# A change to a kernel

A Trainium2 kernel in Tile for eight cores. Each change is traced through the code before it is run; then its result is given, and at the end why.

## The reference

~~~python
import numpy as np
import jax
import jax.numpy as jnp
def _softmax(x, axis=-1):
    return jax.nn.softmax(x, axis=axis)
def _gelu(x):
    return jax.nn.gelu(x, approximate=True)
def _silu(x):
    return jax.nn.silu(x)
def _sigmoid(x):
    return jax.nn.sigmoid(x)
def _layernorm(x, axis=-1, eps=1e-05):
    m = jnp.mean(x, axis=axis, keepdims=True)
    v = jnp.var(x, axis=axis, keepdims=True)
    return (x - m) / jnp.sqrt(v + eps)
def _scatter_add(tgt, idx, src, axis=0):
    return tgt.at[idx].add(src)
def _segment_sum(src, seg, n):
    return jax.ops.segment_sum(src, seg, n)
kernel_name = 'mk_sandwich_d1_jaxref_r8_deb0f5'
def setup_float32(seed: int=0):
    np.random.seed(seed)
    _w = jnp.asarray
    def _L0_attn_setup():
        import jax, jax.numpy as jnp
        import numpy as np
        B, S, H = (4, 512, 128)
        GAMMA = 0.96875
        def decay_mask(seq_len, gamma, dtype=jnp.float32):
            i = jnp.arange(seq_len)[:, None]
            j = jnp.arange(seq_len)[None, :]
            exp = (i - j).astype(dtype)
            return jnp.where(i >= j, jnp.power(jnp.asarray(gamma, dtype), exp), jnp.zeros((), dtype))
        key = jax.random.key(0)
        ks = jax.random.split(key, 6)
        sc = 1.0 / np.sqrt(H)
        return {'x': jax.random.normal(ks[0], (B, S, H), dtype=jnp.float32), 'Wq': jax.random.normal(ks[1], (H, H), dtype=jnp.float32) * sc, 'bq': jax.random.normal(ks[2], (H,), dtype=jnp.float32) * 0.01, 'Wk': jax.random.normal(ks[3], (H, H), dtype=jnp.float32) * sc, 'bk': jax.random.normal(ks[4], (H,), dtype=jnp.float32) * 0.01, 'Wv': jax.random.normal(ks[5], (H, H), dtype=jnp.float32) * sc}
    _L0_attn_in = _L0_attn_setup()
    def _L0_ffn_setup():
        import jax, jax.numpy as jnp
        import numpy as np
        D_IN, D_HID = (128, 512)
        def _ternary(key, shape):
            return jax.random.randint(key, shape, -1, 2).astype(jnp.float32)
        def _tlin(x, w, s):
            return jnp.einsum('bsi,oi->bso', x, w) * s
        key = jax.random.key(0)
        ks = jax.random.split(key, 12)
        inv = lambda fan: 1.0 / np.sqrt(fan).astype(np.float32)
        return {'x': jax.random.normal(ks[0], (4, 256, D_IN), dtype=jnp.float32), 'w1_w': _ternary(ks[1], (D_HID, D_IN)), 'w1_s': jax.random.uniform(ks[2], (D_HID,), dtype=jnp.float32) * inv(D_IN), 'w2_w': _ternary(ks[3], (D_HID, D_IN)), 'w2_s': jax.random.uniform(ks[4], (D_HID,), dtype=jnp.float32) * inv(D_IN), 'h1_w': _ternary(ks[5], (D_HID, D_HID)), 'h1_s': jax.random.uniform(ks[6], (D_HID,), dtype=jnp.float32) * inv(D_HID), 'h2_w': _ternary(ks[7], (D_HID, D_HID)), 'h2_s': jax.random.uniform(ks[8], (D_HID,), dtype=jnp.float32) * inv(D_HID), 'w3_w': _ternary(ks[9], (D_IN, D_HID)), 'w3_s': jax.random.uniform(ks[10], (D_IN,), dtype=jnp.float32) * inv(D_HID)}
    _L0_ffn_in = _L0_ffn_setup()
    _d = {'L0_attn_x': _L0_attn_in['x'], 'L0_attn_Wq': _L0_attn_in['Wq'], 'L0_attn_bq': _L0_attn_in['bq'], 'L0_attn_Wk': _L0_attn_in['Wk'], 'L0_attn_bk': _L0_attn_in['bk'], 'L0_attn_Wv': _L0_attn_in['Wv'], 'L0_ffn_w1_w': _L0_ffn_in['w1_w'], 'L0_ffn_w1_s': _L0_ffn_in['w1_s'], 'L0_ffn_w2_w': _L0_ffn_in['w2_w'], 'L0_ffn_w2_s': _L0_ffn_in['w2_s'], 'L0_ffn_h1_w': _L0_ffn_in['h1_w'], 'L0_ffn_h1_s': _L0_ffn_in['h1_s'], 'L0_ffn_h2_w': _L0_ffn_in['h2_w'], 'L0_ffn_h2_s': _L0_ffn_in['h2_s'], 'L0_ffn_w3_w': _L0_ffn_in['w3_w'], 'L0_ffn_w3_s': _L0_ffn_in['w3_s']}
    _x0 = _d['L0_attn_x']
    _d['L0_attn_x'] = jax.random.normal(jax.random.fold_in(jax.random.key(0), 1), (8, 1024, 128), dtype=_x0.dtype)
    del _x0
    return _d
def reference_float32(L0_attn_x, L0_attn_Wq, L0_attn_bq, L0_attn_Wk, L0_attn_bk, L0_attn_Wv, L0_ffn_w1_w, L0_ffn_w1_s, L0_ffn_w2_w, L0_ffn_w2_s, L0_ffn_h1_w, L0_ffn_h1_s, L0_ffn_h2_w, L0_ffn_h2_s, L0_ffn_w3_w, L0_ffn_w3_s):
    def _L0_attn_ref(x, Wq, bq, Wk, bk, Wv):
        import jax, jax.numpy as jnp
        import numpy as np
        B, S, H = (4, 512, 128)
        GAMMA = 0.96875
        def decay_mask(seq_len, gamma, dtype=jnp.float32):
            i = jnp.arange(seq_len)[:, None]
            j = jnp.arange(seq_len)[None, :]
            exp = (i - j).astype(dtype)
            return jnp.where(i >= j, jnp.power(jnp.asarray(gamma, dtype), exp), jnp.zeros((), dtype))
        seq_len = x.shape[1]
        q = jnp.einsum('bsh,oh->bso', x, Wq) + bq
        k = jnp.einsum('bsh,oh->bso', x, Wk) + bk
        v = jnp.einsum('bsh,oh->bso', x, Wv)
        D = decay_mask(seq_len, GAMMA, x.dtype)
        scores = jnp.einsum('bqh,bkh->bqk', q, k) * D[None]
        return jnp.einsum('bqk,bkh->bqh', scores, v)
    def _L0_ffn_ref(x, w1_w, w1_s, w2_w, w2_s, h1_w, h1_s, h2_w, h2_s, w3_w, w3_s):
        import jax, jax.numpy as jnp
        import numpy as np
        D_IN, D_HID = (128, 512)
        def _ternary(key, shape):
            return jax.random.randint(key, shape, -1, 2).astype(jnp.float32)
        def _tlin(x, w, s):
            return jnp.einsum('bsi,oi->bso', x, w) * s
        h = jax.nn.silu(_tlin(x, w1_w, w1_s)) * _tlin(x, w2_w, w2_s)
        h = jax.nn.gelu(_tlin(h, h1_w, h1_s), approximate=False)
        h = jax.nn.gelu(_tlin(h, h2_w, h2_s), approximate=False)
        return _tlin(h, w3_w, w3_s)
    x = L0_attn_x
    x = x + _layernorm(_L0_attn_ref(_layernorm(x, axis=-1), L0_attn_Wq, L0_attn_bq, L0_attn_Wk, L0_attn_bk, L0_attn_Wv), axis=-1)
    x = x + _layernorm(_L0_ffn_ref(_layernorm(x, axis=-1), L0_ffn_w1_w, L0_ffn_w1_s, L0_ffn_w2_w, L0_ffn_w2_s, L0_ffn_h1_w, L0_ffn_h1_s, L0_ffn_h2_w, L0_ffn_h2_s, L0_ffn_w3_w, L0_ffn_w3_s), axis=-1)
    return x
_drawn_inputs = setup_float32
def setup_float32(seed=0):
    import zlib
    import numpy as np
    out = dict(_drawn_inputs(seed))
    spreads = {}
    factors = {'L0_attn_bq': 6.818, 'L0_attn_bk': 8.0}
    for name, (base, spread) in spreads.items():
        noise = np.random.default_rng([zlib.crc32(name.encode()), seed]).standard_normal(out[name].shape)
        drawn = base * np.exp(spread * noise) if base else spread * noise
        out[name] = jnp.asarray(drawn.astype(out[name].dtype))
    for name, factor in factors.items():
        out[name] = (out[name] * factor).astype(out[name].dtype)
    return out
def setup_inputs():
    return {k: jnp.asarray(v).astype(jnp.bfloat16) for k, v in setup_float32(0).items()}
def reference(**inputs):
    out = reference_float32(**{k: v.astype(jnp.float32) for k, v in inputs.items()})
    return jax.tree.map(lambda v: v.astype(jnp.bfloat16), out)
~~~

## The kernel

This version passes the check below. Lines that stand in the diff are not repeated here, as marked.

~~~python
# ... lines 1 to 224 stand in the diff
~~~

## The check

Each version is built for the chip and then run in the instruction-level simulator with its race detector on. The run must end, and the outputs must be finite and agree with the reference within bounds. A version can fail by a data race, a semaphore race, a deadlock, NaN or inf, wrong values, a read of memory that it has not written, or a refusal by the build. The simulator fills memory that was never written with NaN and refuses most reads of bytes that still belong to an earlier tile. Tile gives a tile its slot at its first write; tiles of one tag take their slots in the order in which the code first writes them, while other ready work may be reordered; a deadlock over slots is found when the kernel is built.

## Change 1, to the kernel above

~~~diff
--- before.py
+++ after.py
@@ -1,224 +1,423 @@
 import numpy as np
+import ml_dtypes
 from concourse import mybir
 BF = mybir.dt.bfloat16
 F32 = mybir.dt.float32
 AF = mybir.ActivationFunctionType
 OP = mybir.AluOpType
+ET = mybir.EngineType
 GAMMA = 0.96875
 EPS = 1e-5
 def input_shard_spec():
     return {"L0_attn_x": (("core_a", "core_b", "hbm"), None, None)}
 def kernel(tc, ins, outs):
     nc = tc.nc
+    PE, ACT, DVE, POOL = nc.tensor, nc.scalar, nc.vector, nc.gpsimd
     out = outs[0]
     x_d = ins["L0_attn_x"][0]
     p = np.arange(128)
-    t = np.arange(2)
-    pos = 2 * p[:, None] + t[None, :]
+    pos = 2 * p[:, None] + np.arange(2)[None, :]
     colpos = pos.T.reshape(256)
     g = np.float64(GAMMA)
-    qdec = np.broadcast_to(g ** colpos, (128, 256))
-    mask = (g ** (-pos))[:, :, None] * (colpos[None, None, :] >= pos[:, :, None])
-    kdec = np.stack([g ** (-(256.0 * q + pos)) for q in range(4)], axis=1).reshape(128, 8)
-    ident = np.eye(128)
-    cent = np.eye(128) - 1.0 / 128.0
-    cst_np = np.concatenate([qdec, mask.reshape(128, 512), kdec], axis=1).astype(np.float32)
-    cst_d = nc.inline_tensor(cst_np, name="cst")
-    import ml_dtypes
-    idc_d = nc.inline_tensor(np.concatenate([ident, cent], axis=1).astype(ml_dtypes.bfloat16), name="idc")
+    causal = (colpos[None, None, :] >= pos[:, :, None]).reshape(128, 512)
+    idc_np = np.concatenate([np.eye(128), np.eye(128) - 1.0 / 128.0], axis=1)
+    idc_d = nc.inline_tensor(idc_np.astype(ml_dtypes.bfloat16), name="idc")
+    msk_d = nc.inline_tensor(causal.astype(ml_dtypes.bfloat16), name="msk")
+    cst_d = nc.inline_tensor(np.concatenate([g ** pos, EPS * g ** (-2.0 * pos)], axis=1).astype(np.float32), name="cst")
     with (
         tc.sbuf_pool(name="const", bufs=1) as cp,
-        tc.sbuf_pool(name="work", bufs=2) as wp,
-        tc.psum_pool(name="pmm", bufs=4) as pmm,
-        tc.psum_pool(name="ptp", bufs=2) as ptp,
+        tc.sbuf_pool(name="work", bufs=4) as wp,
+        tc.psum_pool(name="pmm", bufs=5) as pmm,
         tc.psum_pool(name="pac", bufs=1) as pac,
+        tc.manual_schedule(engines={ET.PE, ET.Activation, ET.DVE, ET.Pool}),
     ):
+        def mm():
+            return pmm.tile([128, 512], F32, name="mm")
         every = [cp.tile([128, 8, 2, 128], BF, name=f"every{q}") for q in range(4)]
+        x_sb = cp.tile([128, 8, 128], BF, name="x_sb")
+        xv = x_d.rearrange("(q p t) h -> p q t h", q=4, p=128)
+        xs = x_sb[:].rearrange("p (q t) h -> p q t h", t=2)
+        wn = cp.tile([128, 3, 128], BF, name="wn")
+        xT = [cp.tile([128, 1, 512], BF, name=f"xT{h}") for h in range(2)]
+        idc = cp.tile([128, 2, 128], BF, name="idc")
+        msk = cp.tile([128, 512], BF, name="msk")
+        cst = cp.tile([128, 4], F32, name="cst")
+        brep = cp.tile([128, 2, 128], BF, name="brep")
+        srow = cp.tile([17, 128], BF, name="srow")
+        w12T = cp.tile([128, 2, 512], BF, name="w12T")
+        hT = [cp.tile([128, 4, 512], BF, name=f"hT{i}") for i in range(2)]
+        w3n = cp.tile([128, 512], BF, name="w3n")
+        sy = nc.sync
+        sy.dma_start(out=wn[:, 0, :], in_=ins["L0_attn_Wq"][:, :])
+        POOL.dma_start(out=idc[:], in_=idc_d[:, :].rearrange("p (a b) -> p a b", a=2))
+        sy.dma_start(out=xs[:, 0:2], in_=xv[:, 0:2])
+        sy.dma_start(out=wn[:, 1, :], in_=ins["L0_attn_Wk"][:, :])
+        sy.dma_start_transpose(out=xT[0][:], in_=x_d[0:512, :])
+        POOL.dma_start(out=wn[:, 2, :], in_=ins["L0_attn_Wv"][:, :])
+        POOL.dma_start(out=brep[:, 1, :], in_=ins["L0_attn_bk"].rearrange("(o h) -> o h", o=1).broadcast_to([128, 128]))
+        POOL.dma_start(out=brep[:, 0, :], in_=ins["L0_attn_bq"].rearrange("(o h) -> o h", o=1).broadcast_to([128, 128]))
+        sy.dma_start(out=msk[:], in_=msk_d[:, :])
+        POOL.dma_start(out=cst[:], in_=cst_d[:, :])
+        sy.dma_start(out=xs[:, 2:4], in_=xv[:, 2:4])
+        sy.dma_start_transpose(out=xT[1][:], in_=x_d[512:1024, :])
+        sy.dma_start_transpose(out=w12T[:, 0:1, :], in_=ins["L0_ffn_w1_w"][:, :])
+        sy.dma_start_transpose(out=w12T[:, 1:2, :], in_=ins["L0_ffn_w2_w"][:, :])
+        for i, n in enumerate(("w1_s", "w2_s", "h1_s", "h2_s")):
+            POOL.dma_start(out=srow[4 * i:4 * i + 4, :], in_=ins["L0_ffn_" + n].rearrange("(m p) -> m p", m=4))
+        POOL.dma_start(out=srow[16:17, :], in_=ins["L0_ffn_w3_s"].rearrange("(m p) -> m p", m=1))
+        sy.dma_start_transpose(out=hT[0][:], in_=ins["L0_ffn_h1_w"][:, :])
+        sy.dma_start(out=w3n[:], in_=ins["L0_ffn_w3_w"][:, :])
+        sy.dma_start_transpose(out=hT[1][:], in_=ins["L0_ffn_h2_w"][:, :])
+        ID, CE = idc[:, 0, :], idc[:, 1, :]
+        GPOS, EPSG = cst[:, 0:2], cst[:, 2:4]
+        mh = cp.tile([128, 4], F32, name="mh")
+        epst = cp.tile([128, 1], F32, name="epst")
+        jk = cp.tile([128, 4], F32, name="jk")
+        DVE.memset(epst[:], EPS)
+        DVE.memset(mh[:], -0.5)
+        ACT.activation(jk[:, 0:1], epst[:], AF.Sqrt)
+        def rstd_act(dst, var, bias):
+            sd = wp.tile([128, 2], F32, name="rs_sd")
+            ACT.activation(sd[:], var, AF.Sqrt, bias=bias)
+            DVE.reciprocal(dst, sd[:])
+            return sd
+        def rstd_pool(dst, var, eps_add=None):
+            n = var.shape[1]
+            if eps_add is not None:
+                tmp = wp.tile([128, 2], F32, name="rs_tmp")
+                POOL.tensor_scalar(tmp[:, :n], var, eps_add[0], eps_add[1], OP.mult, OP.add)
+                var = tmp[:, :n]
+            POOL.tensor_tensor(dst, var, mh[:, :n], OP.pow)
+        wT = cp.tile([128, 3, 128], BF, name="wT")
+        w1 = cp.tile([128, 3, 128], BF, name="w1")
+        ps_w = [None, None]
+        def prep_stage1():
+            ps_w[0] = mm()
+            for i in range(2):
+                PE.matmul(ps_w[0][:, 128 * i:128 * i + 128], lhsT=wn[:, i, :], rhs=ID, start=True, stop=True)
+            ACT.activation(w1[:, 0:2].rearrange("p a b -> p (a b)"), ps_w[0][:, :256], AF.Copy)
+        def prep_stage2():
+            ps_w[1] = mm()
+            PE.matmul(ps_w[1][:, 0:256], lhsT=CE, rhs=w1[:, 0:2].rearrange("p a b -> p (a b)"), start=True, stop=True)
+            ACT.activation(wT[:, 0:2].rearrange("p a b -> p (a b)"), ps_w[1][:, :256], AF.Copy)
+        def prep_v1():
+            PE.matmul(ps_w[0][:, 256:384], lhsT=wn[:, 2, :], rhs=CE, start=True, stop=True)
+            ACT.activation(w1[:, 2, :], ps_w[0][:, 256:384], AF.Copy)
+        def prep_v2():
+            PE.matmul(ps_w[1][:, 256:384], lhsT=CE, rhs=w1[:, 2, :], start=True, stop=True)
+            ACT.activation(wT[:, 2, :], ps_w[1][:, 256:384], AF.Copy)
+        x1 = cp.tile([128, 8, 128], F32, name="x1")
+        x1nT = [cp.tile([128, 512], BF, name=f"x1nT{h}") for h in range(2)]
+        Sps = pac.tile([128, 128], F32, name="Sps")
+        pa = pac.tile([128, 4, 128], F32, name="pa")
+        tps = pac.tile([128, 4, 256], BF, name="tps")
+        Q = [dict() for _ in range(4)]
+        def T(q, key, shape, dt=F32):
+            Q[q][key] = t = cp.tile(shape, dt, name=f"{key}_{q}")
+            return t
+        def stats(q, key, src):
+            st = wp.tile([128, 2, 6], F32, name=key + "_st")
+            ag = T(q, key, [128, 2, 2])
+            for t in range(2):
+                DVE.bn_stats(st[:, t, :], src[:, 2 * q + t, :])
+            for t in range(2):
+                DVE.bn_aggr(ag[:, t, :], st[:, t, :])
+        def ln1_sd(q):
+            sd = T(q, "sd", [128, 2])
+            ACT.activation(sd[:], Q[q]["l1"][:, :, 1], AF.Sqrt, bias=epst[:])
+        def ln1_diag(q, split):
+            dg = T(q, "dg", [128, 2, 128], BF)
+            sd = Q[q]["sd"]
+            DVE.tensor_scalar(dg[:, 0, :], ID, sd[:, 0:1], None, OP.mult)
+            if split:
+                ACT.activation(dg[:, 1, :], ID, AF.Copy, scale=sd[:, 1:2])
+            else:
+                DVE.tensor_scalar(dg[:, 1, :], ID, sd[:, 1:2], None, OP.mult)
+        def ln1_small(q):
+            var = Q[q]["l1"][:, :, 1]
+            vs = T(q, "vs", [128, 2])
+            ep = T(q, "ep", [128, 2])
+            DVE.scalar_tensor_tensor(vs[:], var, EPS, GPOS, OP.add, OP.mult)
+            DVE.reciprocal(vs[:], vs[:])
+            DVE.scalar_tensor_tensor(ep[:], var, EPS, EPSG, OP.add, OP.mult)
+        def xcols(q, t=None):
+            v = xT[q // 2][:, 0, 256 * (q % 2):256 * (q % 2) + 256].rearrange("h (p t) -> h t p", t=2)
+            return v if t is None else v[:, t, :]
+        def qk_mm(q):
+            ps, dg = mm(), Q[q]["dg"]
+            Q[q]["pqk"] = ps
+            for i, w in enumerate((1, 0)):
+                o = ps[:, 256 * i:256 * i + 256]
+                PE.matmul(o.rearrange("h (t p) -> h t p", t=2), lhsT=wT[:, w, :], rhs=xcols(q), start=True, stop=False)
+                PE.matmul(o, lhsT=brep[:, w, :], rhs=dg[:].rearrange("p a b -> p (a b)"), start=False, stop=True)
+        def qk_evac(q, eng=(0, 1)):
+            kT, qT = T(q, "kT", [128, 256], BF), T(q, "qT", [128, 256], BF)
+            for i, d in enumerate((kT, qT)):
+                src = Q[q]["pqk"][:, 256 * i:256 * i + 256]
+                if eng[i] == 0:
+                    ACT.activation(d[:], src, AF.Copy)
+                else:
+                    DVE.tensor_copy(d[:], src)
+        def kv_mm(q):
+            ps = Q[q]["pkv"] = mm()
+            for t in range(2):
+                o = 256 * t
+                if q < 3:
+                    PE.matmul(ps[:, o:o + 256], lhsT=xcols(q, t), rhs=wT[:, 1:3, :].rearrange("p a b -> p (a b)"), start=True, stop=False, skip_group_check=True)
+                    PE.matmul(ps[:, o:o + 128], lhsT=Q[q]["dg"][:, t, :], rhs=brep[:, 1, :], start=False, stop=True, skip_group_check=True)
+                else:
+                    PE.matmul(ps[:, o + 128:o + 256], lhsT=xcols(q, t), rhs=wT[:, 2, :], start=True, stop=True)
+        def v_evac(q, dve=False):
+            v = T(q, "v", [128, 2, 128], BF)
+            for t in range(2):
+                src, vs = Q[q]["pkv"][:, 256 * t + 128:256 * t + 256], Q[q]["vs"][:, t:t + 1]
+                if dve:
+                    DVE.tensor_scalar(v[:, t, :], src, vs, None, OP.mult)
+                else:
+                    ACT.activation(v[:, t, :], src, AF.Copy, scale=vs)
+        def kn_evac(q, dve=False):
+            kn = T(q, "kn", [128, 2, 128], BF)
+            src = Q[q]["pkv"][:].rearrange("p (t a) -> p t a", t=2)[:, :, 0:128]
+            sc = float(GAMMA ** (-256 * q))
+            if dve:
+                DVE.tensor_scalar(kn[:], src, sc, None, OP.mult)
+            else:
+                ACT.activation(kn[:], src, AF.Copy, scale=sc)
+        def scores(q):
+            ps = Q[q]["psc"] = mm()
+            for t in range(2):
+                PE.matmul(ps[:, 256 * t:256 * t + 256], lhsT=Q[q]["kT"][:, 128 * t:128 * t + 128], rhs=Q[q]["qT"][:], start=True, stop=True)
+        def mask(q):
+            s = T(q, "sc", [128, 2, 256], BF)
+            DVE.tensor_tensor(s[:].rearrange("p a b -> p (a b)"), Q[q]["psc"][:], msk[:], OP.mult)
+        def state(q):
+            for t in range(2):
+                PE.matmul(Sps[:], lhsT=Q[q]["kn"][:, t, :], rhs=Q[q]["v"][:, t, :], start=(q == 0 and t == 0), stop=(t == 1), skip_group_check=True)
+        def snap(q, dve=False):
+            S = T(q, "S", [128, 128], BF)
+            sc = float(GAMMA ** (256 * (q + 1)))
+            if dve:
+                DVE.tensor_scalar(S[:], Sps[:], sc, None, OP.mult)
+            else:
+                ACT.activation(S[:], Sps[:], AF.Copy, scale=sc)
+        def pv(q):
+            s, v = Q[q]["sc"], Q[q]["v"]
+            for t in range(2):
+                cs = slice(128 * t, 128 * t + 128)
+                o = pa[:, 2 * (q % 2) + t, :]
+                PE.matmul(o, lhsT=s[:, 0, cs], rhs=v[:, 0, :], start=True, stop=False)
+                PE.matmul(o, lhsT=s[:, 1, cs], rhs=v[:, 1, :], start=False, stop=(q == 0))
+                if q > 0:
+                    PE.matmul(o, lhsT=Q[q]["qT"][:, cs], rhs=Q[q - 1]["S"][:], start=False, stop=True)
+        def squares(q):
+            ss = T(q, "ss", [128, 2])
+            junk = wp.tile([128, 128], BF, name="junk")
+            for t in range(2):
+                ACT.activation(junk[:], pa[:, 2 * (q % 2) + t, :], AF.Square, accum_out=ss[:, t:t + 1])
+        def ra(q, pool):
+            va, r = T(q, "va", [128, 2]), T(q, "ra", [128, 2])
+            DVE.scalar_tensor_tensor(va[:], Q[q]["ss"][:], 1.0 / 128.0, Q[q]["ep"][:], OP.mult, OP.add)
+            if pool:
+                rstd_pool(r[:], va[:])
+            else:
+                rstd_act(r[:], va[:], 0.0)
+        def resid1(q):
+            for t in range(2):
+                c = 2 * q + t
+                DVE.scalar_tensor_tensor(x1[:, c, :], pa[:, c % 4, :], Q[q]["ra"][:, t:t + 1], x_sb[:, c, :], OP.mult, OP.add)
+        def r2(q, pool):
+            r = T(q, "r2", [128, 2])
+            if pool:
+                rstd_pool(r[:], Q[q]["l2"][:, :, 1], (1.0, EPS))
+            else:
+                return rstd_act(r[:], Q[q]["l2"][:, :, 1], epst[:])
+        def xn2(q):
+            xn = T(q, "xn", [128, 2, 128], BF)
+            for t in range(2):
+                DVE.tensor_scalar(xn[:, t, :], x1[:, 2 * q + t, :], Q[q]["l2"][:, t, 0:1], Q[q]["r2"][:, t:t + 1], OP.subtract, OP.mult)
+        def xn2_T(q):
+            for t in range(2):
+                PE.transpose(tps[:, q, 128 * t:128 * t + 128], Q[q]["xn"][:, t, :], ID)
+        def xn2_evac(q):
+            DVE.tensor_copy(x1nT[q // 2][:, 256 * (q % 2):256 * (q % 2) + 256], tps[:, q, :])
+        scol = cp.tile([128, 17], F32, name="scol")
+        w3s = cp.tile([128, 512], BF, name="w3s")
+        w3T = cp.tile([128, 4, 128], BF, name="w3T")
+        def scales():
+            ps = mm()
+            PE.matmul(ps[:, 0:17], lhsT=srow[:], rhs=idc[0:17, 0, 0:17], start=True, stop=True)
+            DVE.tensor_copy(scol[:], ps[:, 0:17])
+        def w3_scale():
+            DVE.tensor_scalar(w3s[:], w3n[:], scol[:, 16:17], None, OP.mult)
+        def w3_T():
+            ps = mm()
+            for kt in range(4):
+                PE.matmul(ps[:, 128 * kt:128 * kt + 128], lhsT=w3s[:, 128 * kt:128 * kt + 128], rhs=CE, start=True, stop=True)
+            ACT.activation(w3T[:].rearrange("p a b -> p (a b)"), ps[:], AF.Copy)
+        prep_stage1()
+        stats(0, "l1", x_sb)
+        prep_stage2()
+        ln1_sd(0)
+        ln1_diag(0, True)
+        stats(1, "l1", x_sb)
+        qk_mm(0)
+        ln1_sd(1)
+        qk_evac(0)
+        prep_v1()
+        prep_v2()
+        ln1_diag(1, False)
+        ln1_small(0)
+        scores(0)
+        mask(0)
+        kv_mm(0)
+        qk_mm(1)
+        v_evac(0)
+        qk_evac(1)
+        kn_evac(0)
+        pv(0)
+        scores(1)
+        ln1_small(1)
+        mask(1)
+        squares(0)
+        kv_mm(1)
+        v_evac(1)
+        state(0)
+        snap(0)
+        ra(0, False)
+        pv(1)
+        resid1(0)
+        squares(1)
+        stats(0, "l2", x1)
+        ra(1, False)
+        r2(0, False)
+        resid1(1)
+        xn2(0)
+        xn2_T(0)
+        stats(1, "l2", x1)
+        kn_evac(1)
+        state(1)
+        snap(1)
+        sd = r2(1, False)
+        xn2_evac(0)
+        stats(2, "l1", x_sb)
+        ln1_sd(2)
+        stats(3, "l1", x_sb)
+        ln1_sd(3)
+        xn2(1)
+        xn2_T(1)
+        xn2_evac(1)
+        ACT.activation(jk[:, 1:2], Q[3]["sd"][:, 0:1], AF.Silu)
+        scales()
         with tc.collective(
             replica_groups=[list(range(8))], shared_outs=[e[:] for e in every], sems=4
         ) as cc:
-            x_sb = cp.tile([128, 8, 128], BF, name="x_sb")
-            xv = x_d.rearrange("(q p t) h -> p q t h", q=4, p=128)
-            for q in range(4):
-                nc.sync.dma_start(out=x_sb[:, 2 * q:2 * q + 2, :], in_=xv[:, q])
-            idc = cp.tile([128, 2, 128], BF, name="idc")
-            nc.scalar.dma_start(out=idc[:], in_=idc_d[:, :].rearrange("p (a b) -> p a b", a=2))
-            ID, CE = idc[:, 0, :], idc[:, 1, :]
-            wqkv = cp.tile([128, 3, 128], BF, name="wqkv")
-            for i, n in enumerate(("Wq", "Wk", "Wv")):
-                nc.scalar.dma_start(out=wqkv[:, i, :], in_=ins["L0_attn_" + n][:, :])
-            cst = cp.tile([128, 776], F32, name="cst")
-            nc.scalar.dma_start(out=cst[:], in_=cst_d[:, :])
-            vecb = cp.tile([128, 19], BF, name="vecb")
-            nc.gpsimd.dma_start(out=vecb[:, 0:1], in_=ins["L0_attn_bq"][:].rearrange("(p o) -> p o", o=1))
-            nc.gpsimd.dma_start(out=vecb[:, 1:2], in_=ins["L0_attn_bk"][:].rearrange("(p o) -> p o", o=1))
-            nc.gpsimd.dma_start(out=vecb[:, 2:3], in_=ins["L0_ffn_w3_s"][:].rearrange("(p o) -> p o", o=1))
-            for i, n in enumerate(("w1_s", "w2_s", "h1_s", "h2_s")):
-                nc.gpsimd.dma_start(out=vecb[:, 3 + 4 * i:7 + 4 * i], in_=ins["L0_ffn_" + n][:].rearrange("(p m) -> p m", m=4))
-            w12n = cp.tile([128, 2, 4, 128], BF, name="w12n")
-            nc.sync.dma_start(out=w12n[:, 0], in_=ins["L0_ffn_w1_w"].rearrange("(p m) i -> p m i", m=4))
-            nc.sync.dma_start(out=w12n[:, 1], in_=ins["L0_ffn_w2_w"].rearrange("(p m) i -> p m i", m=4))
-            h1n = cp.tile([128, 4, 512], BF, name="h1n")
-            nc.sync.dma_start(out=h1n[:], in_=ins["L0_ffn_h1_w"].rearrange("(p m) i -> p m i", m=4))
-            h2n = cp.tile([128, 4, 512], BF, name="h2n")
-            nc.sync.dma_start(out=h2n[:], in_=ins["L0_ffn_h2_w"].rearrange("(p m) i -> p m i", m=4))
-            w3n = cp.tile([128, 512], BF, name="w3n")
-            nc.sync.dma_start(out=w3n[:], in_=ins["L0_ffn_w3_w"][:, :])
-            vec = cp.tile([128, 19], F32, name="vec")
-            nc.gpsimd.tensor_copy(vec[:], vecb[:])
-            bq, bk, s3 = vec[:, 0:1], vec[:, 1:2], vec[:, 2:3]
+            G = [cp.tile([128, 4, 512], BF, name=f"g{h}") for h in range(2)]
+            U1 = [cp.tile([128, 4, 512], BF, name=f"u1{h}") for h in range(2)]
+            U2 = [cp.tile([128, 4, 512], BF, name=f"u2{h}") for h in range(2)]
             def scl(i, m):
-                return vec[:, 3 + 4 * i + m:4 + 4 * i + m]
-            QDEC = cst[:, 0:256]
-            MASK = cst[:, 256:768]
-            KDEC = cst[:, 768:776]
-            mh = cp.tile([128, 8], F32, name="mh")
-            nc.gpsimd.memset(mh[:], -0.5)
-            def rstd(dst, var, n, scale=None):
-                tmp = wp.tile([128, 8], F32, name="rs_tmp", bufs=4)
-                if scale is None:
-                    nc.gpsimd.tensor_scalar(tmp[:, :n], var, EPS, None, OP.add)
-                else:
-                    nc.gpsimd.tensor_scalar(tmp[:, :n], var, scale, EPS, OP.mult, OP.add)
-                nc.gpsimd.tensor_tensor(dst, tmp[:, :n], mh[:, :n], OP.pow)
-            wT = cp.tile([128, 3, 128], BF, name="wT")
-            ps = pmm.tile([128, 512], F32, name="mm")
-            for i in range(3):
-                nc.tensor.matmul(ps[:, 128 * i:128 * i + 128], lhsT=wqkv[:, i, :], rhs=(CE if i == 2 else ID), start=True, stop=True)
-            nc.scalar.activation(wT[:].rearrange("p a b -> p (a b)"), ps[:, :384], AF.Copy)
-            xn = cp.tile([128, 8, 128], BF, name="xn")
-            xnT = cp.tile([128, 4, 256], BF, name="xnT")
-            def layernorm_T(src, dst, dstT, q):
-                st = wp.tile([128, 2, 6], F32, name="ln_st", bufs=3)
-                ag = wp.tile([128, 2, 2], F32, name="ln_ag", bufs=3)
-                rs = wp.tile([128, 2], F32, name="ln_rs", bufs=3)
-                for tt in range(2):
-                    nc.vector.bn_stats(st[:, tt, :], src[:, 2 * q + tt, :])
-                    nc.vector.bn_aggr(ag[:, tt, :], st[:, tt, :])
-                rstd(rs[:], ag[:, :, 1], 2)
-                for tt in range(2):
-                    nc.vector.tensor_scalar(dst[:, 2 * q + tt, :], src[:, 2 * q + tt, :], ag[:, tt, 0:1], rs[:, tt:tt + 1], OP.subtract, OP.mult)
-                pt = ptp.tile([128, 1024], BF, name="tp")
-                for tt in range(2):
-                    nc.tensor.transpose(pt[:, 128 * tt:128 * tt + 128], dst[:, 2 * q + tt, :], ID)
-                nc.vector.tensor_copy(dstT, pt[:, :256])
-            x1 = cp.tile([128, 8, 128], F32, name="x1")
-            x1n = cp.tile([128, 8, 128], BF, name="x1n")
-            x1nT = [cp.tile([128, 512], BF, name=f"x1nT{h}") for h in range(2)]
-            Sps = pac.tile([128, 128], F32, name="Sps")
-            S_sb = None
-            for q in range(4):
-                layernorm_T(x_sb, xn, xnT[:, q, :], q)
-                pq = pmm.tile([128, 512], F32, name="mm")
-                nc.tensor.matmul(pq[:, 0:256], lhsT=wT[:, 0, :], rhs=xnT[:, q, :], start=True, stop=True)
-                nc.tensor.matmul(pq[:, 256:512], lhsT=wT[:, 1, :], rhs=xnT[:, q, :], start=True, stop=True)
-                qT = wp.tile([128, 256], BF, name="qT")
-                kT = wp.tile([128, 256], BF, name="kT")
-                nc.vector.scalar_tensor_tensor(qT[:], pq[:, 0:256], bq, QDEC, OP.add, OP.mult)
-                nc.scalar.activation(kT[:], pq[:, 256:512], AF.Identity, bias=bk)
-                pv = pmm.tile([128, 512], F32, name="mm")
-                for tt in range(2):
-                    nc.tensor.matmul(pv[:, 128 * tt:128 * tt + 128], lhsT=xnT[:, q, 128 * tt:128 * tt + 128], rhs=wT[:, 2, :], start=True, stop=True)
-                v = wp.tile([128, 2, 128], BF, name="v")
-                nc.scalar.activation(v[:].rearrange("p a b -> p (a b)"), pv[:, :256], AF.Copy)
-                psc = pmm.tile([128, 512], F32, name="mm")
-                for tt in range(2):
-                    nc.tensor.matmul(psc[:, 256 * tt:256 * tt + 256], lhsT=kT[:, 128 * tt:128 * tt + 128], rhs=qT[:], start=True, stop=True)
-                sc = wp.tile([128, 2, 256], BF, name="sc")
-                nc.vector.tensor_tensor(sc[:].rearrange("p a b -> p (a b)"), psc[:], MASK, OP.mult)
-                pa = pac.tile([128, 2, 128], F32, name="pa")
-                for tt in range(2):
-                    cs = slice(128 * tt, 128 * tt + 128)
-                    if q > 0:
-                        nc.tensor.matmul(pa[:, tt, :], lhsT=qT[:, cs], rhs=S_sb[:], start=True, stop=False)
-                    nc.tensor.matmul(pa[:, tt, :], lhsT=sc[:, 0, cs], rhs=v[:, 0, :], start=(q == 0), stop=False)
-                    nc.tensor.matmul(pa[:, tt, :], lhsT=sc[:, 1, cs], rhs=v[:, 1, :], start=False, stop=True)
-                if q < 3:
-                    pk = ptp.tile([128, 1024], BF, name="tp")
-                    kn = wp.tile([128, 2, 128], BF, name="kn")
-                    for tt in range(2):
-                        nc.tensor.transpose(pk[:, 128 * tt:128 * tt + 128], kT[:, 128 * tt:128 * tt + 128], ID)
-                    for tt in range(2):
-                        nc.vector.tensor_scalar(kn[:, tt, :], pk[:, 128 * tt:128 * tt + 128], KDEC[:, 2 * q + tt:2 * q + tt + 1], None, OP.mult)
-                    for tt in range(2):
-                        nc.tensor.matmul(Sps[:], lhsT=kn[:, tt, :], rhs=v[:, tt, :], start=(q == 0 and tt == 0), stop=(tt == 1), skip_group_check=True)
-                    S_sb = wp.tile([128, 128], BF, name="S_sb")
-                    nc.scalar.activation(S_sb[:], Sps[:], AF.Copy, scale=float(GAMMA ** (256 * (q + 1))))
-                ss = wp.tile([128, 2], F32, name="ss", bufs=3)
-                ra = wp.tile([128, 2], F32, name="ra", bufs=3)
+                return scol[:, 4 * i + m:4 * i + m + 1]
+            def gate(h, m):
+                p1, p2 = mm(), mm()
+                PE.matmul(p1[:], lhsT=w12T[:, 0, 128 * m:128 * m + 128], rhs=x1nT[h][:], start=True, stop=True)
+                PE.matmul(p2[:], lhsT=w12T[:, 1, 128 * m:128 * m + 128], rhs=x1nT[h][:], start=True, stop=True)
+                sl = wp.tile([128, 512], BF, name="sl")
+                ACT.activation(sl[:], p1[:], AF.Silu, scale=scl(0, m))
+                DVE.scalar_tensor_tensor(G[h][:, m, :], p2[:], scl(1, m), sl[:], OP.mult, OP.mult)
+                if m == 3:
+                    ACT.activation(jk[:, 2 + h:3 + h], sl[:, 0:1], AF.Gelu)
+            def hidden(i, h, m0, c0=0, n=512):
+                src, dst = (G, U1) if i == 0 else (U1, U2)
+                ps = [mm(), mm()]
+                for kt in range(4):
+                    for j in range(2):
+                        m = m0 + j
+                        PE.matmul(ps[j][:, :n], lhsT=hT[i][:, kt, 128 * m:128 * m + 128], rhs=src[h][:, kt, c0:c0 + n], start=(kt == 0), stop=(kt == 3))
+                for j in range(2):
+                    m = m0 + j
+                    ACT.activation(dst[h][:, m, c0:c0 + n], ps[j][:, :n], AF.Gelu, scale=scl(2 + i, m))
+            def w3_mm(q):
+                u2 = U2[q // 2]
+                pf = Q[q]["pf"] = mm()
+                for t in range(2):
+                    c = 256 * (q % 2) + 128 * t
+                    for kt in range(4):
+                        PE.matmul(pf[:, 128 * t:128 * t + 128], lhsT=u2[:, kt, c:c + 128], rhs=w3T[:, kt, :], start=(kt == 0), stop=(kt == 3))
+            def fin(q):
+                pf = Q[q]["pf"]
+                ss, rf = T(q, "ssf", [128, 2]), T(q, "rf", [128, 2])
                 junk = wp.tile([128, 128], BF, name="junk")
-                for tt in range(2):
-                    nc.scalar.activation(junk[:], pa[:, tt, :], AF.Square, accum_out=ss[:, tt:tt + 1])
-                rstd(ra[:], ss[:], 2, scale=1.0 / 128.0)
-                for tt in range(2):
-                    nc.vector.scalar_tensor_tensor(x1[:, 2 * q + tt, :], pa[:, tt, :], ra[:, tt:tt + 1], x_sb[:, 2 * q + tt, :], OP.mult, OP.add)
-                layernorm_T(x1, x1n, x1nT[q // 2][:, 256 * (q % 2):256 * (q % 2) + 256], q)
-            w12T = cp.tile([128, 2, 4, 128], BF, name="w12T")
-            for i in range(2):
-                pt = ptp.tile([128, 1024], BF, name="tp")
-                for m in range(4):
-                    nc.tensor.transpose(pt[:, 128 * m:128 * m + 128], w12n[:, i, m, :], ID)
-                nc.vector.tensor_copy(w12T[:, i].rearrange("p a b -> p (a b)"), pt[:, :512])
-            hT = []
-            for i, hn in enumerate((h1n, h2n)):
-                ht = cp.tile([128, 4, 4, 128], BF, name=f"hT{i}")
-                for m2 in range(2):
-                    pt = ptp.tile([128, 1024], BF, name="tp")
-                    for mm in range(2):
-                        m = 2 * m2 + mm
-                        for kt in range(4):
-                            o = 512 * mm + 128 * kt
-                            nc.tensor.transpose(pt[:, o:o + 128], hn[:, m, kt::4], ID)
-                    nc.vector.tensor_copy(ht[:, 2 * m2:2 * m2 + 2].rearrange("p a b c -> p (a b c)"), pt[:])
-                hT.append(ht)
-            w3s = cp.tile([128, 512], BF, name="w3s")
-            nc.vector.tensor_scalar(w3s[:], w3n[:], s3, None, OP.mult)
-            w3T = cp.tile([128, 4, 128], BF, name="w3T")
-            ps = pmm.tile([128, 512], F32, name="mm")
-            for kt in range(4):
-                nc.tensor.matmul(ps[:, 128 * kt:128 * kt + 128], lhsT=w3s[:, kt::4], rhs=CE, start=True, stop=True)
-            nc.vector.tensor_copy(w3T[:].rearrange("p a b -> p (a b)"), ps[:])
-            gs, u1, u2 = [], [], []
-            for h in range(2):
-                gt = cp.tile([128, 4, 512], BF, name=f"g{h}")
-                gs.append(gt)
-                for m in range(4):
-                    p1 = pmm.tile([128, 512], F32, name="mm")
-                    nc.tensor.matmul(p1[:], lhsT=w12T[:, 0, m, :], rhs=x1nT[h][:], start=True, stop=True)
-                    p2 = pmm.tile([128, 512], F32, name="mm")
-                    nc.tensor.matmul(p2[:], lhsT=w12T[:, 1, m, :], rhs=x1nT[h][:], start=True, stop=True)
-                    sl = wp.tile([128, 512], BF, name="sl")
-                    nc.scalar.activation(sl[:], p1[:], AF.Silu, scale=scl(0, m))
-                    nc.vector.scalar_tensor_tensor(gt[:, m, :], p2[:], scl(1, m), sl[:], OP.mult, OP.mult)
-            def hidden(src, i, name):
-                res = []
-                for h in range(2):
-                    ut = cp.tile([128, 4, 512], BF, name=f"{name}{h}")
-                    res.append(ut)
-                    for m in range(4):
-                        ps = pmm.tile([128, 512], F32, name="mm")
-                        for kt in range(4):
-                            nc.tensor.matmul(ps[:], lhsT=hT[i][:, m, kt, :], rhs=src[h][:, kt, :], start=(kt == 0), stop=(kt == 3))
-                        nc.scalar.activation(ut[:, m, :], ps[:], AF.Gelu, scale=scl(2 + i, m))
-                return res
-            u1 = hidden(gs, 0, "u1")
-            u2 = hidden(u1, 1, "u2")
-            o_sb = [cp.tile([128, 2, 128], BF, name=f"o{q}") for q in range(4)]
-            for q in range(4):
-                h = q // 2
-                pf = pmm.tile([128, 512], F32, name="mm")
-                for tt in range(2):
-                    c = 256 * (q % 2) + 128 * tt
-                    for kt in range(4):
-                        nc.tensor.matmul(pf[:, 128 * tt:128 * tt + 128], lhsT=u2[h][:, kt, c:c + 128], rhs=w3T[:, kt, :], start=(kt == 0), stop=(kt == 3))
-                ss = wp.tile([128, 2], F32, name="ss", bufs=3)
-                rf = wp.tile([128, 2], F32, name="ra", bufs=3)
-                junk = wp.tile([128, 128], BF, name="junk")
-                for tt in range(2):
-                    nc.scalar.activation(junk[:], pf[:, 128 * tt:128 * tt + 128], AF.Square, accum_out=ss[:, tt:tt + 1])
-                rstd(rf[:], ss[:], 2, scale=1.0 / 128.0)
-                for tt in range(2):
-                    nc.vector.scalar_tensor_tensor(o_sb[q][:, tt, :], pf[:, 128 * tt:128 * tt + 128], rf[:, tt:tt + 1], x1[:, 2 * q + tt, :], OP.mult, OP.add)
-                inc = cc.remote_dma_broadcast_einops(every[q][:], o_sb[q][:], remote_sem=cc.sems[q], repeat="R p t h -> S p R t h")
+                for t in range(2):
+                    ACT.activation(junk[:], pf[:, 128 * t:128 * t + 128], AF.Square, accum_out=ss[:, t:t + 1])
+                rstd_pool(rf[:], ss[:], (1.0 / 128.0, EPS))
+                o_sb = T(q, "o", [128, 2, 128], BF)
+                for t in range(2):
+                    DVE.scalar_tensor_tensor(o_sb[:, t, :], pf[:, 128 * t:128 * t + 128], rf[:, t:t + 1], x1[:, 2 * q + t, :], OP.mult, OP.add)
+            def send(q):
+                inc = cc.remote_dma_broadcast_einops(every[q][:], Q[q]["o"][:], remote_sem=cc.sems[q], repeat="R p t h -> S p R t h")
                 cc.wait_inc(cc.sems[q], inc, acquire=[every[q][:]])
-                nc.sync.dma_start(out=out.rearrange("r (q p t) h -> p q r t h", q=4, p=128)[:, q], in_=every[q][:])
+                sy.dma_start(out=out.rearrange("r (q p t) h -> p q r t h", q=4, p=128)[:, q], in_=every[q][:])
+            for m in range(4):
+                gate(0, m)
+            ln1_diag(2, False)
+            ln1_diag(3, False)
+            ln1_small(2)
+            ln1_small(3)
+            qk_mm(2)
+            qk_evac(2, (1, 1))
+            hidden(0, 0, 0)
+            kv_mm(2)
+            v_evac(2, True)
+            scores(2)
+            mask(2)
+            kn_evac(2, True)
+            qk_mm(3)
+            qk_evac(3, (1, 1))
+            hidden(0, 0, 2)
+            kv_mm(3)
+            v_evac(3, True)
+            scores(3)
+            mask(3)
+            pv(2)
+            state(2)
+            snap(2, True)
+            squares(2)
+            ra(2, True)
+            hidden(1, 0, 0)
+            pv(3)
+            squares(3)
+            ra(3, True)
+            resid1(2)
+            stats(2, "l2", x1)
+            r2(2, True)
+            resid1(3)
+            stats(3, "l2", x1)
+            r2(3, True)
+            w3_scale()
+            w3_T()
+            xn2(2)
+            hidden(1, 0, 2)
+            xn2_T(2)
+            xn2_evac(2)
+            xn2(3)
+            w3_mm(0)
+            xn2_T(3)
+            xn2_evac(3)
+            for m in range(4):
+                gate(1, m)
+            w3_mm(1)
+            fin(0)
+            send(0)
+            fin(1)
+            send(1)
+            hidden(0, 1, 0)
+            hidden(0, 1, 2)
+            hidden(1, 1, 0, 0, 256)
+            hidden(1, 1, 2, 0, 256)
+            hidden(1, 1, 0, 256, 256)
+            w3_mm(2)
+            fin(2)
+            hidden(1, 1, 2, 256, 256)
+            send(2)
+            w3_mm(3)
+            fin(3)
+            send(3)
~~~

### Trace

**1. Hunks in order.**
- Constants: `qdec`, the decay mask and `kdec` go. In come a bf16 causal `msk` [128,512] and `cst` [128,4], holding g^pos and EPS·g^(-2pos).
- Pools: `work` has bufs=4, `pmm` has bufs=5, `pac` holds `Sps`, `pa` and `tps`, and `ptp` is gone. `tc.manual_schedule` covers PE, ACT, DVE and Pool.
- Loads: `xT`, `w12T` and `hT` come by `dma_start_transpose`, all on sync; scales load as rows of `srow` [17,128].
- Attention: LN1 is folded into centred weights, a `brep`×`dg` bias matmul and `vs`/`ep`.
- The collective opens after chunks 0 and 1. Chunks 2 and 3 interleave with the FFN, with four sends as before.

**2. Space.** `pmm` takes 5 banks. `Sps` is padded to one bank, `pa` is 4·128·4 = 2048 B, and `tps` is 4·256·2 = 2048 B. That makes 8 of 8 banks. The largest SBUF items are tens of KiB, far below the limit.

**3. Does the algebra hold without LN1?** `wT` for q and k is C·Wᵀ: stage 1 gives Wᵀ through `rhs=ID`, stage 2 applies `lhsT=CE`. The product with raw x is then sd·(W·xhat). The second matmul adds b[o]·sd[p'], because `dg` is diagonal, so `kT` = sd·k and `qT` = sd·q. `w=1` comes first and `brep[:, 1, :]` is bk, so columns 0:256 are k, as `qk_evac` assumes.
`vs` = 1/((var+EPS)·g^pos). It turns sd_k·sd_v into 1 and supplies g^(-j). The query row keeps a factor sd·g^(-pos). The next layernorm removes that if EPS is scaled by (var+EPS)·g^(-2pos), which is `ep`. `va` = ss/128 + ep matches.

**4. State across chunks.** `kn` carries g^(-256q) and `snap` multiplies by g^(256(q+1)). For chunk q+1 the weight is g^(256(q+1)-j), with the local g^i dropped as in step 3. Consistent for q = 0, 1, 2; q = 3 writes no `kn`, and `state(3)` is never called. The largest scale, g^(-512-255), is about e^24, safe in F32 and bf16.

**5. Layouts.** `xcols` splits `(p t)`, so column t·128+p is position 256q+2p+t, the same as `xv`. `colpos` uses the same t-major order, so `msk` matches `scores`. `hT[i][:, kt, o]` holds input kt·128+p, and G is indexed by m·128+p; `srow` is `(m p)`. `scales` transposes 17 rows with `idc[0:17, 0, 0:17]`, so `scl(i,m)` is column 4i+m and w3_s is column 16. `w3s` scales rows o, and `rhs=CE` then centres over o, so sum of squares over 128 is the variance.

**6. Written bits.** In `qk_mm` the start for columns 256:512 clears the bank's bits, but the first group is already finished. In `kv_mm` the t=0 bias matmul precedes the t=1 start, and the 128-column add falls on bits just set by the 256-column start. The V half gets no stop. The Trainium skill's PSUM page says the last flag has no effect on hardware; `skip_group_check=True` covers both matmuls. `Sps` has its own bank and starts once only. In `pa` each of the four slices closes before the next starts. `tps` is overwritten by transposes, and nothing accumulates there.

**7. PSUM collisions.** `pv(1)` writes `pa[:, 2:4]` while `squares(0)` or `resid1(0)` may read `pa[:, 0:2]`, in the same bank. Both are one tile, and Tile orders same-bank accesses of two engines within a tensor. The same holds for `tps` between `xn2_T` and `xn2_evac`, and for `ps_w[0]` between ACT and `prep_v1`.

**8. Slots of `mm`, numbered by first write.** 1 ps_w0, 2 ps_w1, 3 pqk0, 4 psc0, 5 pkv0, 6 pqk1, 7 psc1, 8 pkv1, 9 scales. Allocation 6 needs one freed; `prep_v1` and its ACT copy stand earlier in the code. Allocation 7 can use ps_w1, and 8 can use pqk0. Gates of half 0 are 10 to 17, and `kn_evac(1)` precedes them. Later: 18 pqk2, 19–20 hidden, 21 pkv2, 22 psc2, 23 pqk3, 24–25, 26 pkv3, 27 psc3, 28–29, 30 w3_T, 31–32, 33 pf0. Each has its fifth predecessor drained earlier in code order.

**9. Does pf0 block the gates?** `w3_mm(0)` fills pf0, whose readers in `fin(0)` stand after all of `gate(1, m)`. Gates take 34–41. In a strict ring, number 38 (gate(1,2), p1) would need pf0's slot, while ACT in program order reaches `fin(0)` only after that gate's Silu: a cycle. But slots come from a free pool. With pf0 held, four remain; 34 and 35 are released by the Silu and multiply of `gate(1, 0)`, so 38 takes one. `w3_mm(1)` then holds a second, with the gates finished. This closes on the free pool; a ring would deadlock.

**10. Other order cycles.** All remaining consumers stand after their producers in code order, so in-order engines cannot cross. `w3_mm(2)` reads U2[1] columns 0:256 for all kt, written by `hidden(1, 1, 0, 0, 256)` and `hidden(1, 1, 2, 0, 256)`. `w3_mm(3)` comes after both 256:512 pieces. `send(0)` sits before `fin(1)`, but every core sends quarter 0 before waiting on it.

**11. Unwritten reads.** `S` 0, 1 and 2 are written before `pv(1)`, `pv(2)` and `pv(3)`. Both halves of `x1nT[1]` are written before `gate(1, 0)`. `sd` 2 and 3 are made before the collective. `jk` is written only. `pkv` of q=3 has K columns unwritten, but `v_evac` reads only 128:256 and 384:512.

**12. Operand rules.** Pool touches only `ss`, `va`, `l2`, `mh` and `tmp`, all SBUF. DVE instructions take at most one PSUM tensor. Narrow PSUM writes are PE transposes only, with even unit-step runs. All DMA transposes are bf16, into SBUF, on one queue, so there are no two transposing streams. ACT `Copy` with `scale=sd[:, 1:2]` uses a [128,1] scale, which the Trainium skill's ScalarE page allows. `bias=0.0` is an immediate.

**13. Semaphores.** One `cc.sems[q]` per quarter, each with one increment set and one wait. `every[q]` is written remotely once and read by the sync store after `acquire`.

**14. Weighing.** No certain fault is found. The riskiest new access is pf0 held across eight gate tiles; it closes on free-pool allocation with `bufs=5`. Smaller doubts are the missing stop on V and builder behaviour under manual scheduling. The forecast is a pass, with a build-time deadlock as the main alternative.

Verdict before the run: it passes the check (chance of passing: 77 in 100).

### Result

The version passed the check.

## Why change 1 passed

A near version gave wrong values:

~~~text
AssertionError: relative error 9.293785e-01 > 2e-2
assert 0.9293784945039709 < 0.02
~~~

From that version to this one:

~~~diff
--- before.py
+++ after.py
@@ -145,11 +145,10 @@
             return v if t is None else v[:, t, :]
         def qk_mm(q):
-            ps = Q[q]["pqk"] = mm()
+            ps, dg = mm(), Q[q]["dg"]
+            Q[q]["pqk"] = ps
             for i, w in enumerate((1, 0)):
-                PE.matmul(ps[:, 256 * i:256 * i + 256].rearrange("h (t p) -> h t p", t=2), lhsT=wT[:, w, :], rhs=xcols(q), start=True, stop=False, skip_group_check=True)
-        def qk_bias(q):
-            ps, dg = Q[q]["pqk"], Q[q]["dg"]
-            for i, w in enumerate((1, 0)):
-                PE.matmul(ps[:, 256 * i:256 * i + 256], lhsT=brep[:, w, :], rhs=dg[:].rearrange("p a b -> p (a b)"), start=False, stop=True, skip_group_check=True)
+                o = ps[:, 256 * i:256 * i + 256]
+                PE.matmul(o.rearrange("h (t p) -> h t p", t=2), lhsT=wT[:, w, :], rhs=xcols(q), start=True, stop=False)
+                PE.matmul(o, lhsT=brep[:, w, :], rhs=dg[:].rearrange("p a b -> p (a b)"), start=False, stop=True)
         def qk_evac(q, eng=(0, 1)):
             kT, qT = T(q, "kT", [128, 256], BF), T(q, "qT", [128, 256], BF)
@@ -263,5 +262,4 @@
         stats(1, "l1", x_sb)
         qk_mm(0)
-        qk_bias(0)
         ln1_sd(1)
         qk_evac(0)
@@ -274,5 +272,4 @@
         kv_mm(0)
         qk_mm(1)
-        qk_bias(1)
         v_evac(0)
         qk_evac(1)
@@ -367,5 +364,4 @@
             ln1_small(3)
             qk_mm(2)
-            qk_bias(2)
             qk_evac(2, (1, 1))
             hidden(0, 0, 0)
@@ -376,5 +372,4 @@
             kn_evac(2, True)
             qk_mm(3)
-            qk_bias(3)
             qk_evac(3, (1, 1))
             hidden(0, 0, 2)
~~~

In `qk_mm` two accumulation groups share one PSUM bank: k in columns 0:256, q in columns 256:512. The place most easily broken is the order of starts and adds.

By the Trainium skill's PSUM page, a starting matmul clears the written bits of its whole 2 KiB bank in the quadrants it writes. A later matmul without the start flag overwrites where the bit is clear.

Here each pass of the loop issues the projection with `start=True` and at once `PE.matmul(o, lhsT=brep[:, w, :], ... start=False, stop=True)`. The k sum is complete before q's start clears its bits; the data stay, and nothing adds to those columns afterwards.

The near version ran both starts in `qk_mm` and both adds later in `qk_bias`. The second start cleared the bits of columns 0:256, so the k bias matmul replaced the projection: `kT` became bk·sd alone. The q half kept its bits.

`qk_mm` and `qk_bias` run for all four chunks, so the scores of every chunk were then wrong but finite, which fits `relative error 9.293785e-01 > 2e-2`. Its `skip_group_check=True` on these matmuls likely silenced a group check; the message does not name the instructions.

On a chip. No chip run of this version is shown, and a pass in the simulator leaves that open.

The trace in hindsight. The forecast was right. Step 6 decided it: the second start "clears the bank's bits, but the first group is already finished". Step 14 ranked pf0 above this bank; the recount of allocations 1 to 41 holds, and the pass settles the slot doubt and the missing stop on V for the checker.

Step 2 is false in "The largest SBUF items are tens of KiB": the largest tiles, such as `every`, `hT`, `x1` and `G`, take 4096 B per partition. Step 12 is false in "Pool touches only `ss`, `va`, `l2`, `mh` and `tmp`": `rstd_pool` also writes `ra`, `r2` and `rf`, all SBUF, so the closing stands.

No step rested on left-out lines.

To carry over. When matmuls of two accumulation groups in one PSUM bank are reordered, check that every add of the first group is issued before the second group's `start=True`, especially where `skip_group_check=True` is set.
